# Four graph layers: mean, normalised-sum, attention and message aggregation over edges

A Trainium2 kernel in raw Bass, and a series of changes to it. Each change is traced through the code, then its result is given.

The kernel runs four graph layers over 103125 edges, padded to G = 202 groups of TG = 4 tiles of 128 edges. In each edge loop GpSimd gathers source rows by indirect DMA and VectorE builds one-hot matrices. TensorE multiplies the rows, or values computed from them, by the one-hot matrices into PSUM, and VectorE adds each tile's result into a 128-column window of `acc` that starts at the tile's first destination node. Buffers alternate by group parity p, and counting semaphores such as `rows_in`, `onehot_ready`, `sums_ready` and `added` order producers against consumers. Node-wise phases between the loops apply linear layers, batch norm and layer norm, and write row tables to DRAM for the next gather.

## The inputs

The reference program's inputs, by name, type and shape:

~~~text
x: float32 [3125, 64]
src: int32 [103125]
dst: int32 [103125]
edge_attr_64: float32 [103125, 64]
edge_attr_9: float32 [103125, 9]
L0_gnn_W_l: float32 [64, 64]
L0_gnn_b_l: float32 [64]
L0_gnn_W_r: float32 [64, 64]
L0_gnn_gamma: float32 [64]
L0_gnn_beta: float32 [64]
L1_gnn_W: float32 [64, 64]
L1_gnn_b: float32 [64]
L2_gnn_Wq: float32 [64, 128]
L2_gnn_Cqk: float32 [64, 9, 128]
L2_gnn_Cv: float32 [64, 9, 128]
L2_gnn_k_w1: float32 [64, 64]
L2_gnn_k_b1: float32 [64]
L2_gnn_k_w2: float32 [64, 128]
L2_gnn_k_b2: float32 [128]
L2_gnn_v_w1: float32 [64, 64]
L2_gnn_v_b1: float32 [64]
L2_gnn_v_w2: float32 [64, 128]
L2_gnn_v_b2: float32 [128]
L2_gnn_W_out: float32 [128, 64]
L2_gnn_W_self: float32 [64, 64]
L2_gnn_gamma: float32 [64]
L2_gnn_beta: float32 [64]
L3_gnn_W_msg: float32 [128, 64]
L3_gnn_b_msg: float32 [64]
L3_gnn_W_upd: float32 [128, 64]
L3_gnn_b_upd: float32 [64]
~~~

## The kernel

This version passes the check below. Parts that the changes do not touch are left out, as marked.

~~~python
from contextlib import ExitStack
import concourse.bass as bass
from concourse import mybir
F32 = mybir.dt.float32
BF16 = mybir.dt.bfloat16
I32 = mybir.dt.int32
ALU = mybir.AluOpType
ACT = mybir.ActivationFunctionType
AX_X = mybir.AxisListType.X
P = 128
D = 64
N = 3125
E = 103125
TG = 4
GE = TG * P
G = 2 * (-(-E // (2 * GE)))
T = G * TG
EP = T * P
NB = 26
NP = NB * P
PADN = 3200
NC = 8
CW = NP // NC
S_SH = 9
KC = 5
H = 8
HD = 128
EPS = 1e-5
BIG = 1.5e38
assert PADN + P <= NP and PADN >= N and NC * CW == NP and CW <= 512
class Phase:
    sems = []
    def __init__(self, nc, ctx, name):
        self.nc, self.ctx, self.name = nc, ctx, name
    def sem(self, name):
        handle = self.nc.alloc_semaphore(f"{self.name}_{name}")
        self.sems.append(handle)
        return handle
    def sb(self, name, shape, dt=F32):
        return self.ctx.enter_context(self.nc.sbuf_tensor(f"{self.name}_{name}", shape, dt))
    def ps(self, name, shape):
        return self.ctx.enter_context(self.nc.psum_tensor(f"{self.name}_{name}", shape, F32))
def recycle(nc):
    nc.clear_and_free_semaphores(Phase.sems)
    Phase.sems.clear()
    nc.all_engine_barrier()
def setup(nc, dram, sb):
    with ExitStack() as ctx:
        ph = Phase(nc, ctx, "setup")
        loaded = ph.sem("loaded")
        iota_done = ph.sem("iota_done")
        ident_zero = ph.sem("ident_zero")
        ident_done = ph.sem("ident_done")
        dst_float = ph.sem("dst_float")
        base_bcast = ph.sem("base_bcast")
        tables_done = ph.sem("tables_done")
        step = ph.sem("step")
        mask_done = ph.sem("mask_done")
        mask_out = ph.sem("mask_out")
        consts = ph.sem("consts")
        line_cur = ph.sb("line_cur", [P, T], I32)
        line_prev = ph.sb("line_prev", [P, T], I32)
        mask = ph.sb("mask", [P, T])
        dst_f = ph.sb("dst_f", [P, T])
        first_row = ph.sb("first_row", [P, P])
        tmp_i = ph.sb("tmp_i", [P, T], I32)
        base_ps = ph.ps("base_ps", [P, 2, 512])
        block = ctx.enter_context(nc.Block())
        loads = [
            (sb["src_i"][:], dram["src_tab"]), (sb["dst_i"][:], dram["dst_tab"]),
# ... lines 71 to 74 left out
        for name in ("L0_W_l", "L0_W_r", "L1_W", "L2_Wq", "L2_W_out", "L2_W_self"):
            loads.append((sb[name][:], dram[name]))
        for name in ("L0_b_l", "L0_gamma", "L0_beta", "L1_b", "L2_gamma", "L2_beta", "L3_b_upd"):
            loads.append((sb[name][:], dram[name].rearrange("(p a) -> p a", a=1)))
        loads.append((sb["L2_w1"][:, 0:D], dram["L2_k_w1"]))
        loads.append((sb["L2_w1"][:, D:2 * D], dram["L2_v_w1"]))
        loads.append((sb["L2_b1"][0:D, :], dram["L2_k_b1"].rearrange("(p a) -> p a", a=1)))
        loads.append((sb["L2_b1"][D:2 * D, :], dram["L2_v_b1"].rearrange("(p a) -> p a", a=1)))
        loads.append((sb["L2_w2"][0:D, :], dram["L2_k_w2"]))
        loads.append((sb["L2_w2"][D:2 * D, :], dram["L2_v_w2"]))
        loads.append((sb["L2_k_b2"][:], dram["L2_k_b2"].rearrange("(p a) -> p a", a=1)))
        loads.append((sb["L2_v_b2"][:], dram["L2_v_b2"].rearrange("(p a) -> p a", a=1)))
        for name in ("L2_Cqk", "L2_Cv"):
            loads.append((sb[name][:, 0:4, :], dram[name][0:4 * P, :].rearrange("(c p) o -> p c o", p=P)))
            loads.append((sb[name][0:D, 4, :], dram[name][4 * P:, :]))
        loads.append((sb["L3_W_msg"][:, 0:D], dram["L3_W_msg"][0:D, :]))
        loads.append((sb["L3_W_msg"][:, D:2 * D], dram["L3_W_msg"][D:2 * D, :]))
        loads.append((sb["L3_b_msg"][:], dram["L3_b_msg"].partition_broadcast(P)))
# ... lines 93 to 95 left out
        def _(sp):
            for to, frm in loads:
                sp.dma_start(to, frm).then_inc(loaded, 16)
            sp.wait_ge(mask_done, 1)
            sp.dma_start(dram["seg_mask"].rearrange("(p t) -> p t", p=P), mask[:]).then_inc(mask_out, 16)
            sp.wait_ge(mask_out, 16)
        @block.gpsimd
# ... lines 103 to 127 left out
        def _(dve):
# ... lines 129 to 132 left out
            dve.tensor_copy(dst_f[:], sb["dst_i"][:]).then_inc(dst_float, 1)
            dve.tensor_tensor(mask[:], line_cur[:], line_prev[:], ALU.not_equal).then_inc(step, 1)
            dve.tensor_scalar(tmp_i[:], sb["src_i"][:], 7, None, ALU.logical_shift_right).then_inc(step, 1)
            dve.wait_ge(step, 4)
            dve.tensor_scalar(mask[:], mask[:], -BIG, None, ALU.mult).then_inc(mask_done, 1)
            dve.tensor_copy(sb["src_hi"][:], tmp_i[:]).then_inc(step, 1)
            dve.wait_ge(step, 5)
# ... lines 140 to 146 left out
            for k in range(2):
# ... lines 148 to 150 left out
                dve.tensor_scalar(sb["node_of_part"][:, cols], base_ps[:, k, 0:half], sb["iota_col"][:, 0:1],
                                  None, ALU.add).then_inc(tables_done, 1)
        @block.tensor
        def _(pe):
            pe.wait_ge(step, 2)
            pe.wait_ge(dst_float, 1)
            half = T // 2
            for k in range(2):
                mm = nc.tensor.matmul(base_ps[:, k, 0:half], first_row[:], dst_f[:, k * half:(k + 1) * half],
                                      start=True, stop=True)
            mm.then_inc(base_bcast, 1)
def sum_loop(nc, name, dram_table, sb, acc, counts):
    M = D + 1 if counts else D
    with ExitStack() as ctx:
# ... lines 165 to 187 left out
        def _(act):
            def stage(g, n, p, first):
                if not first:
                    act.wait_ge(rows_in[p], 64 * n)
                nc.scalar.copy(idx[p][:], sb["src_i"][:, bass.ds(TG * g, TG)]).then_inc(idx_ready[p], 1)
            for p in range(2):
                stage(p, 0, p, True)
            with act.Fori(1, G // 2) as n:
                for p in range(2):
                    stage(2 * n + p, n, p, False)
        @block.gpsimd
        def _(pool):
            pool.wait_ge(ones_set, 2)
            def gather(g, n, p, first):
                pool.wait_ge(idx_ready[p], n + 1)
                if not first:
                    pool.wait_ge(sums_ready, g - 1)
                pool.sem_inc(pool_go, 1)
                for t in range(TG):
                    pool.indirect_dma_start(
                        rows[p][:, t, 0:D], None, dram_table,
                        bass.IndirectOffsetOnAxis(ap=idx[p][:, t:t + 1], axis=0)).then_inc(rows_in[p], 16)
            for p in range(2):
                gather(p, 0, p, True)
            with pool.Fori(1, G // 2) as n:
                for p in range(2):
                    gather(2 * n + p, n, p, False)
        @block.vector
        def _(dve):
            dve.memset(acc[:], 0.0).then_inc(acc_clear, 1)
            dve.wait_ge(acc_clear, 1)
            for p in range(2):
                dve.memset(rows[p][:], 1.0).then_inc(ones_set, 1)
            if counts:
                dve.memset(zeros[:], 0.0).then_inc(ones_set, 1)
            def build(g, p, first):
                if not first:
                    dve.wait_ge(sums_ready, g - 1)
                dve.tensor_tensor(onehot[p][:],
                                  sb["iota_row"][:].unsqueeze(1).to_broadcast([P, TG, P]),
                                  sb["dst_local"][:, bass.ds(TG * g, TG)].unsqueeze(2).to_broadcast([P, TG, P]),
                                  ALU.is_equal).then_inc(onehot_ready, 1)
                if counts:
                    dve.tensor_tensor(hi[p][:],
                                      sb["iota_row"][:, 0:NB].unsqueeze(1).to_broadcast([P, TG, NB]),
                                      sb["src_hi"][:, bass.ds(TG * g, TG)].unsqueeze(2).to_broadcast([P, TG, NB]),
                                      ALU.is_equal).then_inc(hist_ready, 1)
                    dve.tensor_tensor(lo[p][:],
                                      sb["iota_row"][:].unsqueeze(1).to_broadcast([P, TG, P]),
                                      sb["src_lo"][:, bass.ds(TG * g, TG)].unsqueeze(2).to_broadcast([P, TG, P]),
                                      ALU.is_equal).then_inc(hist_ready, 1)
            def add(g, p):
                for t in range(TG):
                    base = dve.value_load(sb["dst_i"][0:1, bass.ds(TG * g + t, 1)], min_val=0, max_val=PADN)
                    if t == 0:
                        dve.wait_ge(sums_ready, g + 1)
                    if not (isinstance(g, int) and g == 0 and t == 0):
                        dve.wait_ge(added, TG * g + t)
                    dve.tensor_tensor(acc[0:M, bass.ds(base, P)], acc[0:M, bass.ds(base, P)], sums[p][0:M, t, :],
                                      ALU.add).then_inc(added, 1)
            for p in range(2):
                build(p, p, True)
            for p in range(2):
                add(p, p)
                build(p + 2, p, False)
            with dve.Fori(1, G // 2 - 1) as n:
                for p in range(2):
                    add(2 * n + p, p)
                    build(2 * n + p + 2, p, False)
            for p in range(2):
                add(G - 2 + p, p)
            if counts:
                dve.wait_ge(hist_done, 1)
                dve.tensor_copy(sb["out_deg"][:], hist[0:NB, :]).then_inc(hist_copied, 1)
        @block.tensor
        def _(pe):
            if counts:
                pe.wait_ge(ones_set, 3)
                nc.tensor.matmul(hist[0:NB, :], zeros[:, 0:NB], zeros[:], start=True, stop=False)
            def product(g, n, p, first):
                pe.wait_ge(rows_in[p], 64 * (n + 1))
                pe.wait_ge(onehot_ready, g + 1)
                if not first:
                    pe.wait_ge(added, TG * (g - 1))
                if counts:
                    pe.wait_ge(hist_ready, 2 * (g + 1))
                    for t in range(TG):
                        nc.tensor.matmul(hist[0:NB, :], hi[p][:, t, :], lo[p][:, t, :], start=False, stop=False)
                for t in range(TG):
                    mm = nc.tensor.matmul(sums[p][0:M, t, :], rows[p][:, t, :], onehot[p][:, t, :],
                                          start=True, stop=True)
                mm.then_inc(sums_ready, 1)
            for p in range(2):
                product(p, 0, p, True)
            with pe.Fori(1, G // 2) as n:
                for p in range(2):
                    product(2 * n + p, n, p, False)
            if counts:
                nc.tensor.matmul(hist[0:NB, :], zeros[:, 0:NB], zeros[:], start=False, stop=True
                                 ).then_inc(hist_done, 1)
        if counts:
            @block.sync
            def _(sp):
                sp.wait_ge(hist_copied, 1)
                sp.dma_start(dram_deg_of(sb), sb["out_deg"][:]).then_inc(sb["deg_out_sem"], 16)
                sp.wait_ge(sb["deg_out_sem"], 16)
def dram_deg_of(sb):
    return sb["dram_out_deg"].rearrange("(a b) -> a b", a=NB)
def chunks(ps, rows=D):
    return ps[0:rows, :, 0:CW]
def nodes(t, rows=D):
    return t[0:rows, :].rearrange("p (c w) -> p c w", c=NC)
def node_products(nc, ps, terms, rows=D):
    for c in range(NC):
        for k, (w, x) in enumerate(terms):
            mm = nc.tensor.matmul(ps[0:rows, c, 0:CW], w, x[:, c * CW:(c + 1) * CW],
                                  start=(k == 0), stop=(k == len(terms) - 1))
    return mm
def count_reciprocals(nc, sb):
    with ExitStack() as ctx:
        ph = Phase(nc, ctx, "counts")
        spread, deg_in, step, rec_done, src_rec = (ph.sem(n) for n in ("spread", "deg_in", "step", "rec_done", "src_rec"))
        deg = ph.sb("deg", [D, NP])
        ps = ph.ps("ps", [P, NC, 512])
        block = ctx.enter_context(nc.Block())
        @block.sync
        def _(sp):
            sp.dma_start(deg[:], sb["dram_out_deg"].partition_broadcast(D)).then_inc(deg_in, 16)
        @block.tensor
        def _(pe):
            node_products(nc, ps, [(sb["cnt_spread"][:], sb["acc"][0:D + 1, :])]).then_inc(spread, 1)
        @block.vector
        def _(dve):
            dve.wait_ge(spread, 1)
            dve.tensor_scalar(nodes(sb["rec_in"]), chunks(ps), 1.0, None, ALU.max).then_inc(step, 1)
            dve.wait_ge(deg_in, 16)
            dve.tensor_scalar(deg[:], deg[:], 1.0, None, ALU.max).then_inc(step, 1)
            dve.wait_ge(step, 2)
            dve.reciprocal(sb["rec_in"][:], sb["rec_in"][:]).then_inc(rec_done, 1)
            dve.reciprocal(deg[:], deg[:]).then_inc(src_rec, 1)
        @block.scalar
        def _(act):
            act.wait_ge(rec_done, 1)
            nc.scalar.activation(sb["rsqrt_in"][:], sb["rec_in"][:], ACT.Sqrt).then_inc(step, 1)
            act.wait_ge(src_rec, 1)
            nc.scalar.activation(sb["rsqrt_out"][:], deg[:], ACT.Sqrt).then_inc(step, 1)
def node_linear(nc, name, sb, acc, factor, terms, bias, out, relu=False):
    with ExitStack() as ctx:
        ph = Phase(nc, ctx, name)
# ... lines 337 to 341 left out
        def _(dve):
            dve.tensor_tensor(agg[:], acc[0:D, :], factor[:], ALU.mult).then_inc(scaled, 1)
        @block.tensor
        def _(pe):
            pe.wait_ge(scaled, 1)
            node_products(nc, ps, [(w, agg[:] if x is None else x) for w, x in terms]).then_inc(summed, 1)
        @block.scalar
        def _(act):
            act.wait_ge(summed, 1)
            nc.scalar.activation(nodes(out), chunks(ps), ACT.Relu if relu else ACT.Identity,
                                 bias=bias[:, 0:1]).then_inc(done, 1)
def batch_norm(nc, name, sb, h, gamma, beta, relu):
    with ExitStack() as ctx:
# ... lines 355 to 361 left out
        def _(dve):
            dve.tensor_reduce(total, h[:, 0:N], AX_X, ALU.add).then_inc(step, 1)
            dve.wait_ge(step, 1)
            dve.tensor_scalar(mean, total, 1.0 / N, None, ALU.mult).then_inc(step, 1)
            dve.wait_ge(step, 2)
            dve.tensor_scalar(h[:], h[:], mean, None, ALU.subtract).then_inc(step, 1)
            dve.wait_ge(step, 3)
            dve.tensor_tensor(sq[:], h[:, 0:N], h[:, 0:N], ALU.mult).then_inc(step, 1)
            dve.wait_ge(step, 4)
            dve.tensor_reduce(sqsum, sq[:], AX_X, ALU.add).then_inc(step, 1)
            dve.wait_ge(step, 5)
            dve.tensor_scalar(var, sqsum, 1.0 / N, EPS, ALU.mult, ALU.add).then_inc(var_done, 1)
            dve.wait_ge(std_done, 1)
            dve.reciprocal(rstd, std).then_inc(step, 1)
            dve.wait_ge(step, 6)
            dve.tensor_tensor(scale, rstd, gamma[:], ALU.mult).then_inc(affine, 1)
        @block.scalar
        def _(act):
            act.wait_ge(var_done, 1)
            nc.scalar.activation(std, var, ACT.Sqrt).then_inc(std_done, 1)
            act.wait_ge(affine, 1)
            nc.scalar.activation(h[:], h[:], ACT.Relu if relu else ACT.Identity, bias=beta[:, 0:1],
                                 scale=scale).then_inc(std_done, 1)
def add_layer_norm(nc, name, sb, x, h):
    with ExitStack() as ctx:
        ph = Phase(nc, ctx, name)
        step, sum_done, mean_done, sq_done, var_done, std_done, done = (
            ph.sem(n) for n in ("step", "sum_done", "mean_done", "sq_done", "var_done", "std_done", "done"))
        sq = ph.sb("sq", [D, NP])
        ps = ph.ps("ps", [P, NC, 512])
        block = ctx.enter_context(nc.Block())
        @block.vector
        def _(dve):
            dve.tensor_tensor(x[:], x[:], h[:], ALU.add).then_inc(sum_done, 1)
            dve.wait_ge(mean_done, 1)
            dve.tensor_tensor(nodes(x), nodes(x), chunks(ps), ALU.subtract).then_inc(step, 1)
            dve.wait_ge(step, 1)
            dve.tensor_tensor(sq[:], x[:], x[:], ALU.mult).then_inc(sq_done, 1)
            dve.wait_ge(var_done, 1)
            dve.tensor_scalar(nodes(sq), chunks(ps), EPS, None, ALU.add).then_inc(step, 1)
            dve.wait_ge(std_done, 1)
            dve.reciprocal(sq[:], sq[:]).then_inc(step, 1)
            dve.wait_ge(step, 3)
            dve.tensor_tensor(x[:], x[:], sq[:], ALU.mult).then_inc(done, 1)
        @block.tensor
        def _(pe):
            pe.wait_ge(sum_done, 1)
            node_products(nc, ps, [(sb["mean_mat"][:], x)]).then_inc(mean_done, 1)
            pe.wait_ge(sq_done, 1)
            node_products(nc, ps, [(sb["mean_mat"][:], sq)]).then_inc(var_done, 1)
        @block.scalar
        def _(act):
            act.wait_ge(step, 2)
            nc.scalar.activation(sq[:], sq[:], ACT.Sqrt).then_inc(std_done, 1)
def write_rows(nc, name, sb, x, terms, width, outs, factor=None, bias=None):
    with ExitStack() as ctx:
        ph = Phase(nc, ctx, name)
        scaled, made, copied, out_sem = (ph.sem(n) for n in ("scaled", "made", "copied", "out"))
        rows = ph.sb("rows", [P, NB, width])
        xs = ph.sb("xs", [D, NP])
        ps = ph.ps("ps", [P, 2, 512])
        block = ctx.enter_context(nc.Block())
        per = 512 // width
        rounds = [range(r, min(r + per, NB)) for r in range(0, NB, per)]
        @block.vector
        def _(dve):
            if factor is None:
                dve.tensor_copy(xs[:], x[:]).then_inc(scaled, 1)
            else:
                dve.tensor_tensor(xs[:], x[:], factor[:], ALU.mult).then_inc(scaled, 1)
            for r, blocks in enumerate(rounds):
                dve.wait_ge(made, r + 1)
                k = len(blocks)
                src = ps[:, r % 2, 0:k * width].rearrange("p (b w) -> p b w", b=k)
                dst = rows[:, blocks[0]:blocks[0] + k, :]
                if bias is None:
                    dve.tensor_copy(dst, src).then_inc(copied, 1)
                else:
                    nc.vector.tensor_copy(dst[:, :, 0:D], src[:, :, 0:D])
                    dve.tensor_tensor(dst[:, :, D:2 * D], src[:, :, D:2 * D],
                                      bias[:].unsqueeze(1).to_broadcast([P, k, D]), ALU.add).then_inc(copied, 1)
        @block.tensor
        def _(pe):
            pe.wait_ge(scaled, 1)
            for r, blocks in enumerate(rounds):
                if r >= 2:
                    pe.wait_ge(copied, r - 1)
                for b in blocks:
                    at = (b - blocks[0]) * width
                    for col, w in terms:
                        o = ps[:, r % 2, at + col:at + col + (D if w is None else w.shape[1])]
                        if w is None:
                            mm = nc.tensor.transpose(o, xs[:, b * P:(b + 1) * P], sb["ident"][0:D, 0:D])
                        else:
                            mm = nc.tensor.matmul(o, xs[:, b * P:(b + 1) * P], w, start=True, stop=True)
                mm.then_inc(made, 1)
        @block.sync
        def _(sp):
            sp.wait_ge(copied, len(rounds))
            n = 0
            for to, col, w in outs:
                full = to.shape[0] // P
                sp.dma_start(to[0:full * P, :].rearrange("(b p) f -> p b f", p=P),
                             rows[:, 0:full, col:col + w]).then_inc(out_sem, 16)
                n += 16
                if to.shape[0] % P:
                    sp.dma_start(to[full * P:, :], rows[0:to.shape[0] % P, full, col:col + w]).then_inc(out_sem, 16)
                    n += 16
            sp.wait_ge(out_sem, n)
def attention_loop(nc, dram, sb):
    with ExitStack() as ctx:
# ... lines 473 to 565 left out
        def _(pool):
            def gather(g, n, p, first):
                pool.wait_ge(idx_ready[p], n + 1)
                if not first:
                    pool.wait_ge(xt_ps, g - 1)
                pool.sem_inc(pool_go, 1)
                for t in range(TG):
                    pool.indirect_dma_start(
                        rows[p][:, t, :], None, dram["x_twice"],
                        bass.IndirectOffsetOnAxis(ap=idx[p][:, t:t + 1], axis=0)).then_inc(rows_in[p], 16)
            for p in two:
                gather(p, 0, p, True)
            with pool.Fori(1, G // 2) as n:
                for p in two:
                    gather(2 * n + p, n, p, False)
        @block.sync
        def _(sp):
            def load(g, n, p, first):
# ... lines 584 to 595 left out
                sp.dma_start(dst[p][:].rearrange("p t e -> p (t e)"),
                             dram["dst_line"][bass.ds(g * GE + 1, GE)].partition_broadcast(P)).then_inc(dst_in[p], 16)
                if not first:
                    sp.wait_ge(q_ps, g - 1)
# ... lines 600 to 602 left out
                if not first:
                    sp.wait_ge(scan2, g - 1)
                sp.dma_start(mask[p][:, 0:GE], dram["seg_mask"][edges].partition_broadcast(H)).then_inc(mask_in[p], 16)
            for p in two:
                load(p, 0, p, True)
# ... lines 608 to 611 left out
        def _(pe):
            def body(g, n, p, front, back):
# ... lines 614 to 647 left out
                if back:
                    pe.wait_ge(ex_sb, g)
                    if front:
                        pe.wait_ge(xt_sb, g + 1)
                        pe.sem_inc(pe_go, 1)
                    nc.tensor.matmul(b_xt_ex[:], sb["head_spread"][:], ex[q][:, 0:GE], start=True, stop=True)
                    nc.tensor.matmul(b_attn[:, 0:1], sb["head_spread"][:], ex[q][:, GE:GE + 1], start=True,
                                     stop=True).then_inc(ex_ps, 1)
                if front:
# ... lines 657 to 677 left out
                if back:
                    pe.wait_ge(vt_sb, 2 * g)
                    pe.wait_ge(scatter_ready, g)
                    for t in range(TG):
                        nc.tensor.matmul(b_wk_sum[:, t * P:(t + 1) * P], vt[q][:, t, :], onehot[q][:, t, :],
                                         start=True, stop=True)
                    for t in range(TG):
                        mm = nc.tensor.matmul(b_wv_den[0:H, t * P:(t + 1) * P], et[q][:, t, :], onehot[q][:, t, :],
                                              start=True, stop=True)
                    mm.then_inc(sum_ps, 1)
            scaled_before = sb["attn_scaled"]
            run_groups(pe, body)
        @block.vector
        def _(dve):
            scaled_before = sb["attn_scaled"]
            dve.memset(sb["acc"][:], 0.0).then_inc(dve_set, 1)
            dve.memset(sb["den"][:], 0.0).then_inc(dve_set, 1)
            dve.memset(run[1][:], -BIG).then_inc(dve_set, 1)
            dve.memset(mask[0][:, GE:GE + 1], 0.0).then_inc(dve_set, 1)
            dve.memset(mask[1][:, GE:GE + 1], 0.0).then_inc(dve_set, 1)
            dve.memset(zero[:], 0.0).then_inc(dve_set, 1)
            def backward(t, n):
                a = t[:, 0:n]
                return bass.AP(a.tensor, a.offset + n - 1, [list(a.ap[0]), [-1, n]])
            def body(g, n, p, front, back):
                q = 1 - p
                if front:
                    dve.wait_ge(dst_in[p], 16 * (n + 1))
                    dve.tensor_tensor(pick[p][:], dst[p][:],
                                      sb["node_of_part"][:, bass.ds(TG * g, TG)].unsqueeze(2).to_broadcast([P, TG, P]),
                                      ALU.is_equal).then_inc(gather_ready, 1)
                    dve.wait_ge(sh_in[p], 32 * (n + 1))
                    dve.wait_ge(xt_sb, g + 1)
                    for c in range(KC):
                        r = rows_of[c]
                        dve.tensor_tensor(z[p][0:r, c, :], xt[p][0:r, :], sh[p][0:r, c, :], ALU.mult).then_inc(z_ready, 1)
                if back:
                    dve.wait_ge(attn_ps, g)
                    dve.wait_ge(mask_in[q], 16 * (n + 1) if q == 0 else 16 * (n + 0))
                    dve.tensor_tensor_scan(run[q][:], mask[q][:, 0:GE], b_attn[0:H, :], run[p][:, GE - 1:GE],
                                           ALU.add, ALU.max).then_inc(scan1, 1)
                    dve.wait_ge(scan1, g)
                    back_mask = bass.AP(mask[q][:].tensor, mask[q][:].offset + GE, [list(mask[q][:].ap[0]), [-1, GE]])
                    dve.tensor_tensor_scan(backward(top[q], GE), back_mask, backward(run[q], GE), -BIG,
                                           ALU.add, ALU.max).then_inc(scan2, 1)
                    dve.wait_ge(scan2, g)
                    dve.tensor_tensor(ex[q][:, 0:GE], b_attn[0:H, :], top[q][:], ALU.subtract).then_inc(shifted, 1)
                    dve.scalar_tensor_tensor(out=ex[q][:, GE:GE + 1], in0=run[p][:, GE - 1:GE], scalar=top[q][:, 0:1],
                                             in1=zero[:], op0=ALU.subtract, op1=ALU.min).then_inc(shifted, 1)
                    dve.tensor_tensor(onehot[q][:], sb["iota_row"][:].unsqueeze(1).to_broadcast([P, TG, P]),
# ... lines 728 to 736 left out
                if back:
                    dve.wait_ge(ex_ps, g)
                    dve.wait_ge(vw_ready, g)
                    dve.tensor_tensor(vx[q][:], b_xt_ex[:], vw[q][:], ALU.mult).then_inc(vx_ready, 1)
                    base = dve.value_load(sb["dst_i"][0:1, bass.ds(TG * g - TG, 1)], min_val=0, max_val=PADN)
                    if not (isinstance(g, int) and g == 1):
                        dve.wait_ge(added, g - 1)
                    dve.tensor_tensor(sb["acc"][:, bass.ds(base, 1)], sb["acc"][:, bass.ds(base, 1)], b_attn[:, 0:1],
                                      ALU.mult).then_inc(scaled_before, 1)
                    dve.tensor_tensor(sb["den"][:, bass.ds(base, 1)], sb["den"][:, bass.ds(base, 1)],
                                      ex[q][:, GE:GE + 1], ALU.mult).then_inc(sb["attn_den_scaled"], 1)
                if front:
                    dve.wait_ge(v_ps, g + 1)
                    dve.tensor_tensor(vw[p][:], b_v[:], wv[p][:], ALU.mult).then_inc(vw_ready, 1)
                if back:
                    for t in range(TG):
# ... lines 753 to 763 left out
                        b = dve.tensor_tensor(sb["den"][:, cols], sb["den"][:, cols], b_wv_den[0:H, t * P:(t + 1) * P], ALU.add)
                        b.then_inc(sb["attn_window"] if t < TG - 1 else added, 1)
            dve.wait_ge(dve_set, 6)
            run_groups(dve, body)
def attention_out(nc, sb, h):
    with ExitStack() as ctx:
        ph = Phase(nc, ctx, "attn_out")
        step, spread, scaled, summed, done = (ph.sem(n) for n in ("step", "spread", "scaled", "summed", "done"))
        rec = ph.sb("rec", [P, NP])
        ps = ph.ps("ps", [P, NC, 512])
        block = ctx.enter_context(nc.Block())
        @block.vector
        def _(dve):
            dve.tensor_scalar(sb["den"][:], sb["den"][:], 1e-16, None, ALU.add).then_inc(step, 1)
            dve.wait_ge(step, 1)
            dve.reciprocal(sb["den"][:], sb["den"][:]).then_inc(step, 1)
            dve.wait_ge(spread, 1)
            dve.tensor_tensor(nodes(rec, P), nodes(sb["acc"], P), chunks(ps, P), ALU.mult).then_inc(scaled, 1)
            dve.wait_ge(summed, 1)
            dve.tensor_copy(nodes(h), chunks(ps)).then_inc(done, 1)
        @block.tensor
        def _(pe):
            pe.wait_ge(step, 2)
            node_products(nc, ps, [(sb["head_spread"][:], sb["den"])], P).then_inc(spread, 1)
            pe.wait_ge(scaled, 1)
            node_products(nc, ps, [(sb["L2_W_self"][:], sb["x_t"]), (sb["L2_W_out"][:], rec)]).then_inc(summed, 1)
def message_loop(nc, dram, sb):
    with ExitStack() as ctx:
# ... lines 792 to 813 left out
            def stage(g, p):
                nc.scalar.copy(idx[p][:], sb["src_i"][:, bass.ds(TG * g, TG)]).then_inc(idx_ready[p], 1)
# ... lines 816 to 832 left out
        def _(pool):
            def gather(g, n, p, first):
                pool.wait_ge(idx_ready[p], n + 1)
                if not first:
                    pool.wait_ge(pre_ready, g - 1)
                pool.sem_inc(pool_go, 1)
                for t in range(TG):
                    pool.indirect_dma_start(
                        rows[p][:, t, :], None, dram["a_rows"],
                        bass.IndirectOffsetOnAxis(ap=idx[p][:, t:t + 1], axis=0)).then_inc(rows_in[p], 16)
            for p in two:
                gather(p, 0, p, True)
            with pool.Fori(1, G // 2) as n:
                for p in two:
                    gather(2 * n + p, n, p, False)
        @block.sync
        def _(sp):
            def load(g, p, first):
                if not first:
                    sp.wait_ge(pick_ready, g - 1)
                sp.dma_start(dst[p][:].rearrange("p t e -> p (t e)"),
                             dram["dst_line"][bass.ds(g * GE + 1, GE)].partition_broadcast(P)).then_inc(dst_in[p], 16)
                if not first:
                    sp.wait_ge(picked, g - 1)
                for t in range(TG):
                    base = sp.value_load(sb["dst_i"][0:1, bass.ds(TG * g + t, 1)], min_val=0, max_val=PADN)
                    sp.dma_start(bwin[p][:, t, :], dram["b_rows"][bass.ds(base, P), :]).then_inc(bwin_in[p], 16)
            for p in two:
                load(p, p, True)
            with sp.Fori(1, G // 2) as n:
                for p in two:
                    load(2 * n + p, p, False)
        @block.tensor
        def _(pe):
# ... lines 867 to 875 left out
            def total(g, p, first):
                pe.wait_ge(msg_ready, g + 1)
                pe.wait_ge(onehot_ready, g + 1)
                if not first:
                    pe.wait_ge(added, TG * (g - 1))
                for t in range(TG):
# ... lines 882 to 885 left out
            for p in two:
                total(p, p, True)
                choose(2 + p, 1, p, False)
            with pe.Fori(1, G // 2 - 1) as n:
                for p in two:
                    total(2 * n + p, p, False)
                    choose(2 * n + 2 + p, n + 1, p, False)
            for p in two:
                total(G - 2 + p, p, False)
        @block.vector
        def _(dve):
            def build(g, n, p, first):
                dve.wait_ge(dst_in[p], 16 * (n + 1))
                if not first:
                    dve.wait_ge(sums_ready, g - 1)
                dve.tensor_tensor(pick[p][:], dst[p][:],
                                  sb["node_of_part"][:, bass.ds(TG * g, TG)].unsqueeze(2).to_broadcast([P, TG, P]),
                                  ALU.is_equal).then_inc(pick_ready, 1)
                dve.tensor_tensor(onehot[p][:], sb["iota_row"][:].unsqueeze(1).to_broadcast([P, TG, P]),
                                  sb["dst_local"][:, bass.ds(TG * g, TG)].unsqueeze(2).to_broadcast([P, TG, P]),
                                  ALU.is_equal).then_inc(onehot_ready, 1)
            def join(g, n, p, first):
                dve.wait_ge(rows_in[p], 64 * (n + 1))
                dve.wait_ge(picked, g + 1)
                if not first:
                    dve.wait_ge(msg_ready, g - 1)
                dve.tensor_tensor(pre[p][:], rows[p][:], at_dst[p][:, 0:TG * D].rearrange("p (t d) -> p t d", t=TG),
                                  ALU.add).then_inc(pre_ready, 1)
            def add(g, p):
                for t in range(TG):
                    base = dve.value_load(sb["dst_i"][0:1, bass.ds(TG * g + t, 1)], min_val=0, max_val=PADN)
                    if t == 0:
                        dve.wait_ge(sums_ready, g + 1)
                    if not (isinstance(g, int) and g == 0 and t == 0):
                        dve.wait_ge(added, TG * g + t)
                    cols = bass.ds(base, P)
                    dve.tensor_tensor(sb["acc"][0:D, cols], sb["acc"][0:D, cols], sums[p][0:D, t, :],
                                      ALU.add).then_inc(added, 1)
            dve.memset(sb["acc"][:], 0.0).then_inc(acc_clear, 1)
            dve.wait_ge(acc_clear, 1)
            for p in two:
                build(p, 0, p, True)
            for p in two:
                join(p, 0, p, True)
            for p in two:
                add(p, p)
                build(2 + p, 1, p, False)
                join(2 + p, 1, p, False)
            with dve.Fori(1, G // 2 - 1) as n:
                for p in two:
                    add(2 * n + p, p)
                    build(2 * n + 2 + p, n + 1, p, False)
                    join(2 * n + 2 + p, n + 1, p, False)
            for p in two:
                add(G - 2 + p, p)
def program(nc, dram, out):
    Phase.sems.clear()
    with ExitStack() as ctx:
        sb = {}
        def table(name, shape, dt=F32):
            sb[name] = ctx.enter_context(nc.sbuf_tensor(name, shape, dt))
        for name in ("src_i", "dst_i"):
            table(name, [P, T], I32)
        for name in ("src_hi", "src_lo", "dst_local", "node_of_part"):
            table(name, [P, T])
        table("iota_row", [P, P])
        table("iota_col", [P, 1])
        table("ident", [P, P])
        table("mean_mat", [D, D])
        table("cnt_spread", [D + 1, D])
        table("head_sum", [HD, H])
        table("head_spread", [H, HD])
        for name in ("L0_W_l", "L0_W_r", "L1_W", "L2_W_self", "L3_W_upd_x", "L3_W_upd_a"):
            table(name, [D, D])
        table("L2_W_out", [HD, D])
# ... lines 961 to 971 left out
        table("L3_b_msg", [P, D])
        table("x_t", [D, NP])
        table("acc", [P, NP])
        table("den", [H, NP])
        table("rec_in", [D, NP])
        table("out_deg", [NB, P])
        sb["deg_out_sem"] = ctx.enter_context(nc.semaphore("deg_out"))
        for name in ("attn_scaled", "attn_den_scaled", "attn_window"):
            sb[name] = ctx.enter_context(nc.semaphore(name))
        def scratch(name, shape):
            dram[name] = nc.dram_tensor(name, shape, F32, kind="Internal").ap()
        scratch("seg_mask", (EP,))
        scratch("out_deg_line", (NP,))
        scratch("x1_rows", (NP, D))
        scratch("x_twice", (NP, 2 * D))
        scratch("q_rows", (NP, HD))
        scratch("a_rows", (NP, D))
        scratch("b_rows", (NP, D))
        sb["dram_out_deg"] = dram["out_deg_line"]
        setup(nc, dram, sb)
        with ExitStack() as early:
            for name in ("h", "rsqrt_in", "rsqrt_out"):
                sb[name] = early.enter_context(nc.sbuf_tensor(name, [D, NP], F32))
            sum_loop(nc, "sum0", dram["x"], sb, sb["acc"], True)
            count_reciprocals(nc, sb)
            node_linear(nc, "lin0", sb, sb["acc"], sb["rec_in"],
                        [(sb["L0_W_l"][:], None), (sb["L0_W_r"][:], sb["x_t"])], sb["L0_b_l"], sb["h"])
            batch_norm(nc, "bn0", sb, sb["h"], sb["L0_gamma"], sb["L0_beta"], True)
            add_layer_norm(nc, "ln0", sb, sb["x_t"], sb["h"])
            write_rows(nc, "rows1", sb, sb["x_t"], [(0, None)], D, [(dram["x1_rows"], 0, D)], factor=sb["rsqrt_out"])
            sum_loop(nc, "sum1", dram["x1_rows"], sb, sb["acc"], False)
            node_linear(nc, "lin1", sb, sb["acc"], sb["rsqrt_in"], [(sb["L1_W"][:], None)], sb["L1_b"], sb["h"])
            add_layer_norm(nc, "ln1", sb, sb["x_t"], sb["h"])
        write_rows(nc, "rows2", sb, sb["x_t"], [(0, None), (D, None), (2 * D, sb["L2_Wq"][:])], 4 * D,
                   [(dram["x_twice"], 0, 2 * D), (dram["q_rows"], 2 * D, HD)])
        recycle(nc)
        attention_loop(nc, dram, sb)
        sb["h"] = ctx.enter_context(nc.sbuf_tensor("h_late", [D, NP], F32))
        attention_out(nc, sb, sb["h"])
        batch_norm(nc, "bn2", sb, sb["h"], sb["L2_gamma"], sb["L2_beta"], False)
        add_layer_norm(nc, "ln2", sb, sb["x_t"], sb["h"])
        write_rows(nc, "rows3", sb, sb["x_t"], [(0, sb["L3_W_msg"][:])], 2 * D,
                   [(dram["a_rows"], 0, D), (dram["b_rows"], D, D)], bias=sb["L3_b_msg"])
        message_loop(nc, dram, sb)
        node_linear(nc, "lin3", sb, sb["acc"], sb["rec_in"],
                    [(sb["L3_W_upd_x"][:], sb["x_t"]), (sb["L3_W_upd_a"][:], None)], sb["L3_b_upd"], sb["h"], relu=True)
        add_layer_norm(nc, "ln3", sb, sb["x_t"], sb["h"])
        write_rows(nc, "rows4", sb, sb["x_t"], [(0, None)], D, [(out, 0, D)])
def kernel(**inputs):
    import numpy as np
    import concourse.bacc as bacc
    from concourse.bass_utils import run_bass_kernel_spmd
    nc = bacc.Bacc("TRN2", target_bir_lowering=False, num_devices=1)
    a = {k: np.asarray(v) for k, v in inputs.items()}
    pad = EP - E
    src = np.concatenate([a["src"], np.full(pad, PADN, a["src"].dtype)])
    dst = np.concatenate([a["dst"], np.full(pad, PADN, a["dst"].dtype)])
    arrays = {
        "x": np.concatenate([a["x"], np.zeros((NP - N, D), a["x"].dtype)]),
        "x_t": np.concatenate([a["x"].T, np.zeros((D, NP - N), a["x"].dtype)], axis=1),
        "src_tab": src.reshape(T, P).T,
        "dst_tab": dst.reshape(T, P).T,
        "dst_line": np.concatenate([np.full(1, -1, dst.dtype), dst]),
        "edge_feat": np.concatenate([a["edge_attr_64"].T, np.zeros((D, pad), a["edge_attr_64"].dtype)], axis=1),
        "edge_sh": np.concatenate([a["edge_attr_9"].T, np.zeros((S_SH, pad), a["edge_attr_9"].dtype)], axis=1),
        "L2_Cqk": a["L2_gnn_Cqk"].transpose(1, 0, 2).reshape(S_SH * D, HD),
        "L2_Cv": a["L2_gnn_Cv"].transpose(1, 0, 2).reshape(S_SH * D, HD),
    }
    for name, value in a.items():
        short = name.replace("_gnn_", "_")
        if name[0] == "L" and short not in arrays:
            arrays[short] = value
    arrays = {k: np.ascontiguousarray(v) for k, v in arrays.items()}
    dram = {k: nc.dram_tensor("in_" + k, v.shape, mybir.dt.from_np(v.dtype), kind="ExternalInput").ap()
            for k, v in arrays.items()}
    out = nc.dram_tensor("out", (N, D), F32, kind="ExternalOutput").ap()
    program(nc, dram, out)
    r = run_bass_kernel_spmd(nc, [{"in_" + k: v for k, v in arrays.items()}], core_ids=[0])
    return r.results[0]["out"]
~~~

## The check

Each version is built for the chip and then run in the instruction-level simulator with its race detector on. The run must end, and the outputs must be finite and agree with the reference within bounds. A version can fail by a data race (a PSUM bank conflict among them), a semaphore race, a deadlock, NaN or inf, wrong values, a read of memory that it has not written, or a refusal by the build. The simulator fills memory that was never written with NaN and refuses most reads of bytes that still belong to an earlier tile.

## Change 1, to the kernel above

~~~diff
--- before.py
+++ after.py
@@ -693,8 +693,8 @@
             dve.memset(sb["acc"][:], 0.0).then_inc(dve_set, 1)
             dve.memset(sb["den"][:], 0.0).then_inc(dve_set, 1)
             dve.memset(run[1][:], -BIG).then_inc(dve_set, 1)
-            dve.memset(mask[0][:, GE:GE + 1], 0.0).then_inc(dve_set, 1)
-            dve.memset(mask[1][:, GE:GE + 1], 0.0).then_inc(dve_set, 1)
+            dve.memset(mask[0][:], 0.0).then_inc(dve_set, 1)
+            dve.memset(mask[1][:], 0.0).then_inc(dve_set, 1)
             dve.memset(zero[:], 0.0).then_inc(dve_set, 1)
             def backward(t, n):
                 a = t[:, 0:n]
@@ -916,7 +916,7 @@
                     base = dve.value_load(sb["dst_i"][0:1, bass.ds(TG * g + t, 1)], min_val=0, max_val=PADN)
                     if t == 0:
                         dve.wait_ge(sums_ready, g + 1)
-                    if not (isinstance(g, int) and g == 0 and t == 0):
+                    else:
                         dve.wait_ge(added, TG * g + t)
                     cols = bass.ds(base, P)
                     dve.tensor_tensor(sb["acc"][0:D, cols], sb["acc"][0:D, cols], sums[p][0:D, t, :],
~~~

The change has attention_loop clear the whole of both mask tiles rather than column GE, and drops the wait on added before message_loop's t == 0 add for g above 0. Two things are to be checked: whether each mask memset is ordered before the seg_mask DMA into mask[p][:, 0:GE], and whether each t == 0 add to acc is ordered after the preceding group's last add.

`dve.memset(mask[0][:], 0.0)` now writes columns 0 to 512 of `mask[0]`. SP's `seg_mask` DMA writes `mask[p][:, 0:GE]`, columns 0 to 511. The wait printed in front of that DMA, `sp.wait_ge(scan2, g - 1)`, stands under `if not first:`, and `load(p, 0, p, True)` skips it for g = 0 and 1. The memset counts on `dve_set`, and `dve.wait_ge(dve_set, 6)` holds back VectorE's own stream. The Trainium skill's architecture overview says that engines synchronize only through semaphores. The first DMA and the memset are therefore two unordered writes to 512 shared columns, and a late memset replaces the loaded mask by zeros.

In `message_loop`, group g's t == 0 add needs `added` at 4g. It still waits for `dve.wait_ge(sums_ready, g + 1)`, but `total` asks for `TG * (g - 1)`, one group short. In the tail's `add(G - 2 + p, p)` calls, which have no `build` or `join` between them, group 201's read of `acc` is unordered too, a second fault. `program` calls `attention_loop` before `message_loop`, so the mask race is met first.

Verdict: it fails with a data race.

Result: the version failed with a data race.

~~~text
RaceCondition: Single-core race (core 0)
WRITE(attn_mask0) without proper synchronization with prior op WRITE(attn_mask0) which is DVE instruction #2494, but this WRITE is only synchronized with DVE instructions through #2490. The current op is SDMA packets on HWDGE queue of SP (qSPDynamicHW) engines 0,1,2,3,4,5,6,7 (#49 on engine 0).
Prior Instruction I-2785 : DVE Memset out=[dt.float32@attn_mask0_set:[[513, 8], [1, 513]]] mode=Const constant=0  update:S[attn_dve_set]++1
Current Instruction I-2194 :  SP DMACopy out=[dt.float32@attn_mask0_set:[[513, 8], [1, 512]]] in=[dt.float32@seg_mask_set:[[0, 8], [1, 512]]] queue=qSPDynamicHW mode=Copy oob_is_err=True cce_op=AluOpType.bypass single_packet=False ant_dge_precooked=True  update:S[attn_mask_in0]+=16
~~~

## Change 2, to the kernel above

~~~diff
--- before.py
+++ after.py
@@ -247,10 +247,7 @@
                                       ALU.add).then_inc(added, 1)
             for p in range(2):
                 build(p, p, True)
-            for p in range(2):
-                add(p, p)
-                build(p + 2, p, False)
-            with dve.Fori(1, G // 2 - 1) as n:
+            with dve.Fori(0, G // 2 - 1) as n:
                 for p in range(2):
                     add(2 * n + p, p)
                     build(2 * n + p + 2, p, False)
@@ -272,7 +269,8 @@
                 if counts:
                     pe.wait_ge(hist_ready, 2 * (g + 1))
                     for t in range(TG):
-                        nc.tensor.matmul(hist[0:NB, :], hi[p][:, t, :], lo[p][:, t, :], start=False, stop=False)
+                        nc.tensor.matmul(hist[0:NB, :], hi[p][:, t, :], lo[p][:, t, :], start=False, stop=False,
+                                         skip_group_check=True)
                 for t in range(TG):
                     mm = nc.tensor.matmul(sums[p][0:M, t, :], rows[p][:, t, :], onehot[p][:, t, :],
                                           start=True, stop=True)
~~~

The change moves the first two add and build calls of sum_loop's vector block into a Fori that starts at 0, and passes skip_group_check=True to the inner hist matmuls. Two things are to be checked: whether the waits on added and sums_ready hold the right values at n = 0, and whether hist accumulates unbroken from its opening to its closing matmul.

At n = 0, `add(2 * n + p, p)` handles groups 0 and 1. Its g is a loop expression, so `isinstance(g, int)` is false and every t waits on `added`: for 0, which holds at once, then 1 to 3, then 4 to 7 in group 1, each the number of adds before it. `sums_ready` is awaited at 1 and 2. `build` gets groups 2 and 3 and awaits `sums_ready` at g - 1, again 1 and 2, so `onehot[p]`, `hi[p]` and `lo[p]` are rewritten after the product that read them. The loop runs n = 0 to 99: it adds groups 0 to 199 and builds 2 to 201, and the tail adds 200 and 201.

`hist` gets one opening matmul with `start=True`, 202 * 4 = 808 with `start=False`, and one closing with `start=False, stop=True`. Apart from the keyword, the diff leaves their flags and operands as they were. The other `start=True` matmuls write `sums[p]`, whose four 512-byte slices amount to the 2 KiB bank that such a flag clears. Those matmuls, their order on TensorE and the allocations are the same as in the kernel above, so the accumulation stays unbroken.

Verdict: it passes the check.

Result: the version passed the check.

## Change 3, on top of change 2

~~~diff
--- before.py
+++ after.py
@@ -1,4 +1,4 @@
-from contextlib import ExitStack
+from contextlib import ExitStack, contextmanager
 import concourse.bass as bass
 from concourse import mybir
 F32 = mybir.dt.float32
@@ -29,21 +29,18 @@
 BIG = 1.5e38
 assert PADN + P <= NP and PADN >= N and NC * CW == NP and CW <= 512
 class Phase:
-    sems = []
     def __init__(self, nc, ctx, name):
         self.nc, self.ctx, self.name = nc, ctx, name
     def sem(self, name):
-        handle = self.nc.alloc_semaphore(f"{self.name}_{name}")
-        self.sems.append(handle)
-        return handle
+        return self.ctx.enter_context(self.nc.semaphore(f"{self.name}_{name}"))
     def sb(self, name, shape, dt=F32):
         return self.ctx.enter_context(self.nc.sbuf_tensor(f"{self.name}_{name}", shape, dt))
     def ps(self, name, shape):
         return self.ctx.enter_context(self.nc.psum_tensor(f"{self.name}_{name}", shape, F32))
-def recycle(nc):
-    nc.clear_and_free_semaphores(Phase.sems)
-    Phase.sems.clear()
-    nc.all_engine_barrier()
+@contextmanager
+def phase(nc, name):
+    with ExitStack() as ctx:
+        yield Phase(nc, ctx, name), ctx.enter_context(nc.Block())
 def setup(nc, dram, sb):
     with ExitStack() as ctx:
         ph = Phase(nc, ctx, "setup")
@@ -241,7 +238,7 @@
                     base = dve.value_load(sb["dst_i"][0:1, bass.ds(TG * g + t, 1)], min_val=0, max_val=PADN)
                     if t == 0:
                         dve.wait_ge(sums_ready, g + 1)
-                    if not (isinstance(g, int) and g == 0 and t == 0):
+                    else:
                         dve.wait_ge(added, TG * g + t)
                     dve.tensor_tensor(acc[0:M, bass.ds(base, P)], acc[0:M, bass.ds(base, P)], sums[p][0:M, t, :],
                                       ALU.add).then_inc(added, 1)
@@ -281,8 +278,8 @@
                 for p in range(2):
                     product(2 * n + p, n, p, False)
             if counts:
-                nc.tensor.matmul(hist[0:NB, :], zeros[:, 0:NB], zeros[:], start=False, stop=True
-                                 ).then_inc(hist_done, 1)
+                nc.tensor.matmul(hist[0:NB, :], zeros[:, 0:NB], zeros[:], start=False, stop=True,
+                                 skip_group_check=True).then_inc(hist_done, 1)
         if counts:
             @block.sync
             def _(sp):
@@ -691,8 +688,8 @@
             dve.memset(sb["acc"][:], 0.0).then_inc(dve_set, 1)
             dve.memset(sb["den"][:], 0.0).then_inc(dve_set, 1)
             dve.memset(run[1][:], -BIG).then_inc(dve_set, 1)
-            dve.memset(mask[0][:, GE:GE + 1], 0.0).then_inc(dve_set, 1)
-            dve.memset(mask[1][:, GE:GE + 1], 0.0).then_inc(dve_set, 1)
+            dve.memset(mask[0][:], 0.0).then_inc(dve_set, 1)
+            dve.memset(mask[1][:], 0.0).then_inc(dve_set, 1)
             dve.memset(zero[:], 0.0).then_inc(dve_set, 1)
             def backward(t, n):
                 a = t[:, 0:n]
@@ -914,7 +911,7 @@
                     base = dve.value_load(sb["dst_i"][0:1, bass.ds(TG * g + t, 1)], min_val=0, max_val=PADN)
                     if t == 0:
                         dve.wait_ge(sums_ready, g + 1)
-                    if not (isinstance(g, int) and g == 0 and t == 0):
+                    else:
                         dve.wait_ge(added, TG * g + t)
                     cols = bass.ds(base, P)
                     dve.tensor_tensor(sb["acc"][0:D, cols], sb["acc"][0:D, cols], sums[p][0:D, t, :],
@@ -925,11 +922,7 @@
                 build(p, 0, p, True)
             for p in two:
                 join(p, 0, p, True)
-            for p in two:
-                add(p, p)
-                build(2 + p, 1, p, False)
-                join(2 + p, 1, p, False)
-            with dve.Fori(1, G // 2 - 1) as n:
+            with dve.Fori(0, G // 2 - 1) as n:
                 for p in two:
                     add(2 * n + p, p)
                     build(2 * n + 2 + p, n + 1, p, False)
@@ -937,7 +930,6 @@
             for p in two:
                 add(G - 2 + p, p)
 def program(nc, dram, out):
-    Phase.sems.clear()
     with ExitStack() as ctx:
         sb = {}
         def table(name, shape, dt=F32):
@@ -1002,7 +994,6 @@
             add_layer_norm(nc, "ln1", sb, sb["x_t"], sb["h"])
         write_rows(nc, "rows2", sb, sb["x_t"], [(0, None), (D, None), (2 * D, sb["L2_Wq"][:])], 4 * D,
                    [(dram["x_twice"], 0, 2 * D), (dram["q_rows"], 2 * D, HD)])
-        recycle(nc)
         attention_loop(nc, dram, sb)
         sb["h"] = ctx.enter_context(nc.sbuf_tensor("h_late", [D, NP], F32))
         attention_out(nc, sb, sb["h"])
@@ -1022,10 +1013,10 @@
     nc = bacc.Bacc("TRN2", target_bir_lowering=False, num_devices=1)
     a = {k: np.asarray(v) for k, v in inputs.items()}
     pad = EP - E
-    src = np.concatenate([a["src"], np.full(pad, PADN, a["src"].dtype)])
+    src = np.concatenate([a["src"], np.zeros(pad, a["src"].dtype)])
     dst = np.concatenate([a["dst"], np.full(pad, PADN, a["dst"].dtype)])
     arrays = {
-        "x": np.concatenate([a["x"], np.zeros((NP - N, D), a["x"].dtype)]),
+        "x": a["x"],
         "x_t": np.concatenate([a["x"].T, np.zeros((D, NP - N), a["x"].dtype)], axis=1),
         "src_tab": src.reshape(T, P).T,
         "dst_tab": dst.reshape(T, P).T,
~~~

The change scopes semaphores to phases without recycle, folds message_loop's peeled groups, drops the t == 0 waits on added, widens the mask memsets, gives pad edges source 0 and leaves x unpadded, among smaller edits. Two things are to be checked: whether the seg_mask DMA into mask follows its memset, and whether each group's first add to acc follows the previous group's last.

`dve.memset(mask[0][:], 0.0)` writes columns 0 to 512, and the `seg_mask` DMA writes columns 0 to 511. `load(p, 0, p, True)` skips the printed `sp.wait_ge(scan2, g - 1)`, and `dve.wait_ge(dve_set, 6)` stops VectorE alone. These writes are unordered, a fault in `attention_loop`.

`sum_loop` runs earlier. Group 0's t = 3 add, from `sums[0]`, brings `added` to 4. Group 1's t == 0 add reads `acc` after `dve.wait_ge(sums_ready, g + 1)`, that is 2; the `else:` leaves out `added` at 4. `product(p, 0, p, True)` skips `pe.wait_ge(added, TG * (g - 1))`, so `sums_ready` can reach 2 before that add lands.

The 808 windows of 128 columns share 3328 columns, and the Trainium skill's VectorE page says program order does not make a same-engine read-after-write safe. One intervening op removed the stale read there, but the tail's `add(G - 2 + p, p)` calls have no `build` between them. `message_loop` repeats the fault; `program` reaches `sum_loop` first, so its race on `acc` is met first.

Verdict: it fails with a data race.

Result: the version failed with a data race.

~~~text
RaceCondition: Single-core race (core 0)
READ(acc) without proper synchronization with prior op WRITE(acc) which is DVE instruction #27, but this READ is only synchronized with DVE instructions through #26.
Prior Instruction I-364 : DVE TensorTensor out=[dt.float32@acc_set:R[DVE_tmp_367][[3328, 65], [1, 128]]] in=[dt.float32@acc_set:R[DVE_tmp_367][[3328, 65], [1, 128]], dt.float32@sum0_sums0_set+384:[[512, 65], [1, 128]]] op=AluOpType.add  update:S[sum0_added]++1
Current Instruction I-401 : DVE TensorTensor out=[dt.float32@acc_set:R[DVE_tmp_404][[3328, 65], [1, 128]]] in=[dt.float32@acc_set:R[DVE_tmp_404][[3328, 65], [1, 128]], dt.float32@sum0_sums1_set:[[512, 65], [1, 128]]] op=AluOpType.add  update:S[sum0_added]++1
~~~

## Change 4, to the kernel above

~~~diff
--- before.py
+++ after.py
@@ -927,11 +927,7 @@
                 build(p, 0, p, True)
             for p in two:
                 join(p, 0, p, True)
-            for p in two:
-                add(p, p)
-                build(2 + p, 1, p, False)
-                join(2 + p, 1, p, False)
-            with dve.Fori(1, G // 2 - 1) as n:
+            with dve.Fori(0, G // 2 - 1) as n:
                 for p in two:
                     add(2 * n + p, p)
                     build(2 * n + 2 + p, n + 1, p, False)
@@ -939,7 +935,6 @@
             for p in two:
                 add(G - 2 + p, p)
 def program(nc, dram, out):
-    Phase.sems.clear()
     with ExitStack() as ctx:
         sb = {}
         def table(name, shape, dt=F32):
~~~

The change moves the first two add, build and join calls of message_loop's vector block into a Fori that starts at 0, and removes Phase.sems.clear() from program. Two things are to be checked: whether the waits in add, build and join hold the right values at n = 0, and whether Phase.sems holds only this build's handles when recycle runs.

At n = 0 the loop makes the calls for groups 0 and 1. In `add`, g is a loop expression, so `isinstance(g, int)` is false and `added` is awaited at 0, which holds at once, then at 1 to 3, and at 4 to 7 for group 1. `sums_ready` is awaited at 1 and 2. `build(2 * n + 2 + p, n + 1, p, False)` awaits `dst_in[p]` at 32, the second load of that buffer, and `sums_ready` at 1 and 2. `join` awaits `rows_in[p]` at 128, two gathers of 64, then `picked` at 3 and 4 and `msg_ready` at 1 and 2. The loop runs n = 0 to 99, adding groups 0 to 199 and building 2 to 201; the tail adds 200 and 201.

`sems = []` is made empty with the class. `kernel` creates `nc` and calls `program` once, and handles enter the list through `Phase.sem`, from `setup` onwards. At `recycle(nc)` in a first build the list therefore holds handles of this `nc`. `recycle` empties it, but later phases add more, so a second `kernel` call in the same process would hand `recycle` stale handles; the check builds each version once. Every wait keeps its producer.

Verdict: it passes the check.

Result: the version passed the check.
